# A change to a kernel

A Trainium2 kernel in raw Bass. Each change is traced through the code before it is run; then its result is given, and at the end why.

## The inputs

The reference program's inputs, by name, type and shape:

~~~text
x: float32 [625, 768]
src: int32 [20625]
dst: int32 [20625]
L0_gnn_W: float32 [768, 768]
L0_gnn_b: float32 [768]
L0_ffn_norm1_w: float32 [768]
L0_ffn_norm3_w: float32 [768]
L0_ffn_gate_w: float32 [8, 768]
L0_ffn_w1: float32 [8, 1024, 768]
L0_ffn_b1: float32 [8, 1024]
L0_ffn_w2: float32 [8, 768, 1024]
L0_ffn_b2: float32 [8, 768]
L0_ffn_w3: float32 [8, 1024, 768]
L0_ffn_b3: float32 [8, 1024]
L0_ffn_fc1_w: float32 [2048, 768]
L0_ffn_fc1_b: float32 [2048]
L0_ffn_fc2_w: float32 [768, 2048]
L0_ffn_fc2_b: float32 [768]
L1_gnn_W_fc: float32 [64, 64]
L1_gnn_attn_l: float32 [12, 64]
L1_gnn_attn_r: float32 [12, 64]
L1_gnn_W_res: float32 [64, 64]
L1_ffn_norm_w: float32 [768]
L1_ffn_router_w: float32 [8, 768]
L1_ffn_gate_w: float32 [8, 1536, 768]
L1_ffn_up_w: float32 [8, 1536, 768]
L1_ffn_down_w: float32 [8, 768, 1536]
~~~

## The kernel

This version passes the check below. Parts that the changes do not touch are left out, as marked.

~~~python
import concourse.bass as bass
from concourse import mybir
from contextlib import ExitStack
import struct
F32 = mybir.dt.float32
F16 = mybir.dt.float16
BF16 = mybir.dt.bfloat16
I32 = mybir.dt.int32
ALU = mybir.AluOpType
ACT = mybir.ActivationFunctionType
AX = mybir.AxisListType
T, D, H = 625, 768, 12
HD = D // H
# ... lines 14 to 16 left out
P, NT = 125, 5
# ... lines 18 to 28 left out
NPMAX = NE + (2 * T - NE) // B
NTAB = NPMAX + 1
NS = IS // 128
SPLIT = ((0, 3), (3, 5))
MIXED = (0, 3, 6, 9, 11, 12)
PARTS = (0, 4 * HD, 8 * HD, 11 * HD, D)
RING = 4
WS = 64.0
ROOT = 8.0 ** 0.5
# ... lines 38 to 51 left out
class Phase:
    def __init__(self, sem, name, ic, bias, before):
        self.ic, self.bias, self.n, self.base = ic, bias, B, before
        self.wide = 3 * D
        self.cols = self.wide + (2 if bias else 0)
# ... lines 57 to 74 left out
def bass_gnn_moe_stack(nc, x, src, dst, gnn_w, vecs, gate0, gate1, units0, units_s, units1,
                       bias_out, w_heads, attn_lr, out):
    ctx = ExitStack()
    with ctx:
        def sb(name, shape, dt=F32):
            return ctx.enter_context(nc.sbuf_tensor(name, shape, dt))
        def sem(name):
            return ctx.enter_context(nc.semaphore(name))
        x_slots = nc.dram_tensor("x_slots", [(NTAB + 1) * B, D], F32, kind="Internal").ap()
        y_slots = nc.dram_tensor("y_slots", [(NPMAX + 1) * B, D], F32, kind="Internal").ap()
        steep_d = nc.dram_tensor("steep_d", [3, T], F32, kind="Internal").ap()
# ... lines 86 to 88 left out
        big = sb("big", [128, 7500])
        ext = sb("ext", [128, 6500])
        logs = sb("logs", [P, NT, T])
        mask = sb("mask", [P, NT, T], BF16)
# ... lines 93 to 95 left out
        ident = sb("ident", [128, 128])
# ... lines 97 to 128 left out
        cols = sb("cols", [P, 12, NT])
        a12 = sb("a12", [P, 2, NT, H])
        branch = sb("branch", [P, 2, NT, H])
        region = lambda t, a, n: t[:, a:a + n]
        tD = region(big, 0, KC * T).rearrange("p (c n) -> p c n", c=KC)
        CT = big[0:P, 3750:3750 + NT * T].rearrange("p (t n) -> p t n", t=NT)
        CTD = big[0:PD, 3750:3750 + NT * T].rearrange("p (t n) -> p t n", t=NT)
        absent = z[:, :, :].rearrange("p t d -> p (t d)")[:, 0:NT * T].rearrange("p (t n) -> p t n", t=NT)
        CTh = wl[0:P, :, :].rearrange("p a n -> p (a n)")[:, 2400:2400 + NT * T].rearrange("p (t n) -> p t n", t=NT)
        CTl = wl[0:P, :, :].rearrange("p a n -> p (a n)")[:, 5600:5600 + NT * T].rearrange("p (t n) -> p t n", t=NT)
# ... lines 139 to 142 left out
        xsh = region(big, 0, KC * T // 2).bitcast(F16).rearrange("p (c n) -> p c n", c=KC)
        xsl = region(big, KC * T // 2, KC * T // 2).bitcast(F16).rearrange("p (c n) -> p c n", c=KC)
        junk = [big[0:P, (t * D if t < 4 else 6700):(t * D if t < 4 else 6700) + D] for t in range(NT)]
        yT = region(big, 0, KC * B).rearrange("p (c n) -> p c n", c=KC)
        yrows = region(big, KC * B, 2 * D).rearrange("p (t d) -> p t d", t=2)
        xrows = region(big, 3750, 2 * D).rearrange("p (t d) -> p t d", t=2)
        xTh = region(big, 5286, KC * B // 2).bitcast(F16).rearrange("p (c n) -> p c n", c=KC)
        xTl = region(big, 5814, KC * B // 2).bitcast(F16).rearrange("p (c n) -> p c n", c=KC)
        hh = region(big, 6342, 3 * P).bitcast(F16).rearrange("p (s n) -> p s n", s=2)
        hl = region(big, 6717, 3 * P).bitcast(F16).rearrange("p (s n) -> p s n", s=2)
        bsm = region(big, 7092, 8).rearrange("p (s n) -> p s n", s=RING)
        turned0 = big[0:HALF0 + NE + 1, 3750:3750 + D]
        turned1 = big[0:HALF1, 3750 + D:3750 + 2 * D]
        pick1 = big[0:HALF1, 2592:2592 + T].rearrange("p (t n) -> p t n", t=NT)
        pick0 = ext[0:HALF0 + NE + 1, 5470:5470 + T].rearrange("p (t n) -> p t n", t=NT)
        place0 = big[0:P, 3217:3217 + NT * (HALF0 + NE + 1)].rearrange("p (t n) -> p t n", t=NT)
        place1 = ext[0:P, 6095:6095 + NT * HALF1].rearrange("p (t n) -> p t n", t=NT)
        tbuf = region(big, 7100, 2 * B).rearrange("p (s n) -> p s n", s=2)
        sbuf = region(ext, 4720, 6 * P).rearrange("p (s n) -> p s n", s=2)
        logs16 = logs[:, :, :].rearrange("p t n -> p (t n)").bitcast(F16)
        mask16 = mask[:, :, :].rearrange("p t n -> p (t n)").bitcast(F16)
        rowh = logs16[:, 0:NT * D].rearrange("p (t d) -> p t d", t=NT)
        rowl = [logs16[:, (NT + t) * D:(NT + t + 1) * D] if t < 3 else mask16[:, (t - 3) * D:(t - 2) * D]
                for t in range(NT)]
        place = mask16[:, 2 * D:2 * D + NT * B].rearrange("p (t n) -> p t n", t=NT)
        wg = region(ext, 0, KC * D).rearrange("p (c n) -> p c n", c=KC)
        vst = [(wh if t < 4 else wl)[0:P, :, :].rearrange("p a n -> p (a n)")
               [:, (t % 4) * H * 192:(t % 4 + 1) * H * 192].rearrange("p (h c e) -> p h c e", h=H, c=3)
# ... lines 171 to 177 stand in the diff
        both = sb("both", [128, HD])
        raw32 = raw01[0:P, :, :].rearrange("p a n -> p (a n)")
        wl32 = wl[:, :, :].rearrange("p a n -> p (a n)").bitcast(F32)
        wh32 = wh[:, :, :].rearrange("p a n -> p (a n)").bitcast(F32)
        hot = wl32[:, 0:EU * (TP + TH) // 2].bitcast(F16).rearrange("p (s n) -> p s n", s=EU)
        hot2 = wl32[:, 0:EU * (TP + TH) // 2].rearrange("p (s n) -> p s n", s=EU)
        low_v = wl32[0:PD, 2400:2400 + NT * TH].rearrange("p (t n) -> p t n", t=NT)
        high_r = wh32[0:PD, 0:NT * TH].rearrange("p (t n) -> p t n", t=NT)
        high_v = wh32[0:PD, 1600:1600 + NT * TH].rearrange("p (t n) -> p t n", t=NT)
        prob = raw32[:, 0:NT * T].rearrange("p (s n) -> p s n", s=NT)
        weight = raw32[:, 0:3 * T].rearrange("p (s n) -> p s n", s=3)
        weightT = raw32[:, 3 * T:7 * T].rearrange("p (s n) -> p s n", s=4)
        steep = ext[:, 0:3 * T].rearrange("p (s n) -> p s n", s=3)
        power = wl32[0:P, 0:4 * T].rearrange("p (s n) -> p s n", s=4)
        wcols = wl32[:, 2500:2500 + KC * 132].rearrange("p (c n) -> p c n", c=KC)
        wpair = wl32[:, 3292:3548].rearrange("p (m n) -> p m n", m=2)
        wpairT = wl32[:, 3548:3676]
        attn = raw32[0:2 * H, 7 * T:7 * T + 128]
        attnT = wl32[:, 3676:3700]
        pick = ext[0:H, 2000:2000 + H * P].rearrange("p (h n) -> p h n", h=H)
        values = wh32[0:P, 0:NT * H * (HD + 1)].rearrange("p (t h e) -> p t h e", t=NT, h=H)
        a1T = big[0:H, 3750:4375]
        masked = big[0:P, 4375:4375 + 2 * T].rearrange("p (s n) -> p s n", s=2)
        shiftT = big[0:2 * NT, 5625:5625 + 3 * P].rearrange("p (s n) -> p s n", s=3)
        headT = big[0:HD + 1, 6000:6000 + T]
        headn = big[0:P, 6625:6625 + 2 * NT * HD].rearrange("p (s t e) -> p s t e", s=2, t=NT)
        rows = [[(z, xf)[k][:, t, :] for k in range(2)] for t in range(NT)]
        raw = [raw01[:, 0, :], raw01[:, 1, :], region(ext, 0, 3 * D + 2), region(ext, 2400, 3 * D + 2)]
        iota16 = sb("iota16", [P, TP], F16)
        ps = ctx.enter_context(nc.psum_tensor("ps", [128, 8 * BANK], F32))
        def bank(b, n=1):
            return ps[:, b * BANK:(b + n) * BANK]
        def tiles5(two_banks, parts):
            return two_banks[0:parts, 0:NT * 128].rearrange("p (t n) -> p t n", t=NT)[:, :, 0:P]
        a_row = ps[0:P, 0:T]
        flat_row = ps[0:P, 3 * BANK - 2 * P:3 * BANK - 2 * P + T]
        sumsT = bank(4, 2)[0:HD + 1, 0:T]
        sums = bank(6)[0:P, 0:NT * (HD + 1)].rearrange("p (t e) -> p t e", t=NT)
        shift_ps = bank(7)[0:2 * NT, 0:P]
        def all_heads(t):
            return xw[:, t, :].rearrange("p (h e) -> p h e", h=H)
        def count_banks(g):
            at = (g + 1) % 2 * 4
            b = bank(at, 4)[0:PD, :].rearrange("p (t n) -> p t n", t=4)
            return b[:, :, 0:TH], b[:, 0:2, TH:TH + TQ]
        def score_bank(n, n0=0, n1=T):
            return bank(2 * (n % 2), 2)[0:P, n0:n1]
        def key_blocks(n):
# ... lines 226 to 233 stand in the diff
            return bank((0, 2, 4)[t % 3], 2)[:, 0:KC * 128].rearrange("p (c n) -> p c n", c=KC)[:, :, 0:P]
        def z0_turned(c):
            at = (4 * BANK) + c % 3 * NT * 128
            return ps[:, at:at + NT * 128].rearrange("p (t n) -> p t n", t=NT)[:, :, 0:P]
        def degree_rows():
            return bank(6, 2)[0:P, 0:NT * 128].rearrange("p (t n) -> p t n", t=NT)
        def counts_back(i):
            return bank(6 + i % 2).bitcast(F16)[0:P, 0:NT * 128].rearrange("p (t n) -> p t n", t=NT)[:, :, 0:P]
        def node_sum(t):
            return bank((4, 0, 2, 4, 0)[t], 2)[0:P, 0:D]
        def aggregated(i, n0, n1):
            return bank((i + 1) % 2 * 2, 2)[0:P, n0:n1]
        def residual_bank(t):
            return bank((6, 4, 6, 4, 4)[t], 2)[0:P, 0:D]
        def z_turned(t):
# ... lines 249 to 279 left out
        s_part = sem("s_part")
        s_tp = sem("s_tp")
        s_hmm = sem("s_hmm")
        s_nh = sem("s_node_high")
        s_nl = sem("s_node_low")
        s_deg = sem("s_deg")
        s_agg = sem("s_agg")
        s_aggv = sem("s_aggv")
        s_vh = sem("s_vh")
        s_vl = sem("s_vl")
        s_sides = sem("s_sides")
        s_sidev = sem("s_sidev")
        s_sidea = sem("s_sidea")
        s_wT = sem("s_wT")
        s_wTv = sem("s_wTv")
        s_whi = sem("s_whi")
        s_wlo = sem("s_wlo")
        s_mpv = sem("s_mpv")
        s_mout = sem("s_mout")
        s_mback = sem("s_mback")
        s_mrec = sem("s_mrec")
        s_mfin = sem("s_mfin")
        s_madd = sem("s_madd")
        s_s = sem("s_s")
        s_mx = sem("s_mx")
        s_exp = sem("s_exp")
        s_rd = sem("s_rd")
        s_lg = sem("s_lg")
        s_lge = sem("s_lge")
        s_xrow = sem("s_xrow")
        s_xt = sem("s_xt")
        s_xh = sem("s_xh")
        s_xl = sem("s_xl")
        s_split = sem("s_split")
        s_rest = sem("s_rest")
        s_place = sem("s_place")
        s_tab = sem("s_tab")
        s_shv = sem("s_shv")
# ... lines 318 to 380 left out
        def ffn_sync(sp, ph):
# ... lines 382 to 384 left out
            def load(i, e, u):
# ... lines 386 to 391 left out
                sp.dma_start(raw[u % RING][:, 0:ph.cols], unit).then_inc(ph.raw[u % RING], 16)
# ... lines 393 to 432 left out
        def scalar_steps(act, ph):
            half = ph.n // 2
            def high(i, u):
                unit_loaded(act, ph, i, u)
                act.wait_ge(ph.down, ph.base + i * ph.ic + u + 1)
                if ph.bias:
                    col = raw[u % RING][:, ph.wide:ph.wide + 2]
                    nc.scalar.activation(bsm[:, u % RING, 0:1], col[:, 0:1], ACT.Copy)
                    nc.scalar.activation(bsm[:, u % RING, 1:2], col[:, 1:2], ACT.Copy, scale=WS)
                nc.scalar.activation(wh[:, u % RING, 0:ph.wide], raw[u % RING][:, 0:ph.wide], ACT.Copy,
                                     scale=WS).then_inc(ph.hi, 1)
            def x_high(i, k):
                act.wait_ge(ph.xt, i * 3 + k + 1)
                if ph.bias:
                    ins = nc.scalar.activation(xTh[:, 2 * k:2 * k + 2, 0:ph.n], x_bank(k, ph), ACT.Copy)
                else:
                    for c in range(2):
                        ins = nc.scalar.activation(xTh[:, 2 * k + c, 0:ph.n], x_bank(k, ph)[:, c, :], ACT.Copy,
# ... lines 451 to 462 left out
            def rows_out(i, r, last):
                act.wait_ge(ph.yt, i * 3 + r + 1)
                act.wait_ge(ph.yfree, i + 1)
                nc.scalar.activation(yrows.rearrange("p t d -> p (t d)")[0:half, r * BANK:(r + 1) * BANK],
                                     bank(Y_BANKS[r] if last else 3)[0:half, :], ACT.Copy).then_inc(ph.yr, 1)
            return high, x_high, gate, rows_out
        def ffn_scalar(act, ph, steps, at_last):
            high, x_high, gate, rows_out = steps
            layer = 0 if ph is ph_0 else 1
            def one_pass(i, last):
                for u in range(ph.ic):
# ... lines 474 to 488 left out
                    if u == ph.ic - 3 and last:
                        act.wait_ge(s_pickT, 2 * layer + 1)
                        nc.scalar.activation(pick0, tiles5(bank(6, 2), HALF0 + NE + 1), ACT.Copy).then_inc(s_pick, 1)
                    if u == ph.ic - 2 and last:
                        act.wait_ge(s_pickT, 2 * layer + 2)
                        nc.scalar.activation(pick1, tiles5(bank(6, 2), HALF1), ACT.Copy).then_inc(s_pick, 1)
                act.wait_ge(ph.down, ph.base + (i + 1) * ph.ic + RING)
                act.wait_ge(ph.yt, i * 3 + 3)
                nc.scalar.activation(yT[:, 0:4, :], y_bank(0, 2, ph), ACT.Copy,
# ... lines 498 to 502 left out
            nc.scalar.activation(turned0[0:HALF0, :], bank(4, 2)[0:HALF0, 0:D], ACT.Copy).then_inc(s_turn0, 1)
            act.wait_ge(ph.yt, at_last * 3 + 5)
            nc.scalar.activation(turned1, bank(6, 2)[0:HALF1, 0:D], ACT.Copy).then_inc(s_turn1, 1)
# ... lines 506 to 541 left out
        def ffn_vector(dve, ph, steps, at_last, step, adds):
# ... lines 543 to 569 left out
            def shares_split(layer):
                base_, rel, wsel, at, own = s8[:, 7, 0:1], rs[:, 0:2, :], rs[:, 3, :], rs[:, 2, :], cols[:, 0:2, :]
# ... lines 572 to 594 left out
        def tensor_steps(pe, ph):
            half = ph.n // 2
            def rows_transposed(k):
                for c in range(2):
                    for t in range(2):
                        ins = nc.tensor.transpose(
                            bank(X_BANKS[k])[:, c * 256 + t * half:c * 256 + (t + 1) * half],
                            xrows[0:half, t, (2 * k + c) * 128:(2 * k + c + 1) * 128], ident[0:half, 0:half])
# ... lines 603 to 636 left out
            def out_transposed(i, r, last):
# ... lines 638 to 641 left out
                for b in range(4):
                    t, c = divmod(4 * r + b, KC)
                    ins = nc.tensor.transpose(bank(Y_BANKS[r] if last else 3)[0:half, b * 128:(b + 1) * 128],
                                              yT[:, c, t * half:(t + 1) * half], ident[:, :])
                ins.then_inc(ph.yt, 1)
            return rows_transposed, up, down, out_transposed
        def ffn_tensor(pe, ph, steps, at_last):
# ... lines 649 to 676 left out
            def picks_transposed(half):
                of, n = ((place0, k0), (place1, HALF1))[half]
                for t in range(NT):
                    ins = nc.tensor.transpose(bank(6, 2)[0:n, t * 128:t * 128 + P], of[:, t, 0:n], ident[0:P, 0:P])
# ... lines 681 to 686 left out
            for b, a0, a1 in ((4, 0, HALF0), (6, HALF0, B)):
                for c in range(KC):
                    ins = nc.tensor.transpose(bank(b, 2)[0:a1 - a0, c * 128:(c + 1) * 128], yT[:, c, a0:a1], ident[:, :])
# ... lines 690 to 705 left out
        def _(sp):
# ... lines 707 to 720 left out
            sp.dma_start(x_slots.rearrange("(t p) d -> p t d", p=B // 2),
                         logs[0:B // 2, 0:2, :].rearrange("p t n -> p (t n)")[:, 0:D].unsqueeze(1).to_broadcast([B // 2, 2 * NTAB + 2, D])).then_inc(s_zero, 16)
            sp.dma_start(y_slots[NE * B:(NPMAX + 1) * B, :].rearrange("(t p) d -> p t d", p=B // 2),
                         logs[0:B // 2, 0:2, :].rearrange("p t n -> p (t n)")[:, 0:D].unsqueeze(1).to_broadcast([B // 2, 2 * (NPMAX + 1 - NE), D])).then_inc(s_zero, 16)
            sp.dma_start(y_slots[0:B, :].rearrange("(t p) d -> p t d", p=B // 2),
                         logs[0:B // 2, 0:2, :].rearrange("p t n -> p (t n)")[:, 0:D].unsqueeze(1).to_broadcast([B // 2, 2, D])).then_inc(s_zero, 16)
# ... lines 727 to 736 left out
            for q in range(2):
# ... lines 738 to 740 left out
                sp.dma_start(attn[:, 64 * q:64 * q + 64],
                             attn_lr.rearrange("a (h e) -> (a h) e", e=HD)).then_inc(s_wl, 16)
# ... lines 743 to 757 left out
        def _(pool):
# ... lines 759 to 770 left out
            nc.gpsimd.memset(ident[:, :], 0.0).then_inc(s_const, 1)
            nc.gpsimd.memset(ones[:, :], 1.0).then_inc(s_const, 1)
            pool.wait_ge(s_const, 5)
            nc.gpsimd.affine_select(out=ident[:, :], in_=ident[:, :], compare_op=ALU.not_equal, fill=1.0, base=0,
# ... lines 775 to 808 left out
                pool.wait_ge(s_joined, NT + 2 * t + 1)
                nc.gpsimd.tensor_tensor(xres[:, t, :], xres[:, t, :], z[:, t, :], ALU.add).then_inc(s_joined, 1)
            def rows_joined():
                for t in range(NT):
                    row_joined(t)
            pool.wait_ge(s_logs, 2)
            nc.gpsimd.tensor_tensor(logs[:, :, :], logs[:, :, :], absent, ALU.subtract).then_inc(s_logs, 1)
            def weight_low(n):
                pool.wait_ge(s_whi, n + 1)
                nc.gpsimd.tensor_tensor(pT[:, 1, n % (2 * NT), :, :], key_blocks(n), pT[:, 0, n % (2 * NT), :, :],
                                        ALU.subtract).then_inc(s_wlo, 1)
            def head_joined(h):
                pool.wait_ge(s_mfin, h + 1)
                at = z[:, :, h * HD:(h + 1) * HD]
                nc.gpsimd.tensor_tensor(at, at, outn, ALU.add).then_inc(s_madd, 1)
# ... lines 824 to 830 stand in the diff
            fence(pool, F_MHA)
            scatter(0, xf)
            pool.wait_ge(s_tab, 1)
            ffn_pool(pool, ph_0, last_pass(pool), lambda: None)
            gather()
            pool.wait_ge(s_turn0, 1)
            nc.gpsimd.memset(wcols[:, :, 128:132], 0.0).then_inc(s_fold, 1)
            nc.gpsimd.memset(wpair, 0.0).then_inc(s_fold, 1)
            def head_added(h):
                pool.wait_ge(s_gout, h + 1)
                at = z[:, :, h * HD:(h + 1) * HD]
                nc.gpsimd.tensor_tensor(at, at, headn[:, h % 2, :, :], ALU.add).then_inc(s_gadd, 1)
            for h in range(H):
                for t in range(NT):
                    pool.wait_ge(s_pow, h * NT + t + 1)
# ... lines 846 to 858 left out
        def _(act):
# ... lines 860 to 864 left out
            def squares(g, t):
                own = slice(PARTS[g], PARTS[g + 1])
                nc.scalar.activation(junk[t][:, own], z[:, t, own], ACT.Square,
                                     accum_out=st[:, t, g, 0:1]).then_inc(s_part, 1)
            def rows_high(half):
                act.wait_ge(s_tp, 3 * half + 3)
                for c in range(3 * half, 3 * half + 3):
                    nc.scalar.activation(xsh[:, c, :].rearrange("p (t n) -> p t n", t=NT), z0_turned(c), ACT.Copy)\
                        .then_inc(s_nh, 1)
            def node_high(t):
                act.wait_ge(s_hmm, t + 1)
                nc.scalar.activation(hth[:, t, :], node_sum(t), ACT.Copy, scale=rs[:, 3, t:t + 1]).then_inc(s_nh, 1)
            def upper_counts(g):
# ... lines 878 to 881 left out
                nc.scalar.activation(high_r[:, 0:4, :], main, ACT.Copy, scale=1.0 / FIELD,
                                     bias=ROUND).then_inc(s_high, 1)
                nc.scalar.activation(high_r[:, 4, :].rearrange("p (a n) -> p a n", a=2), tail, ACT.Copy,
                                     scale=1.0 / FIELD, bias=ROUND).then_inc(s_high, 1)
                act.wait_ge(s_high, 3 * g + 2)
                nc.scalar.activation(high_v[:, :, :], high_r[:, :, :], ACT.Copy, bias=-ROUND).then_inc(s_high, 1)
# ... lines 888 to 893 left out
            nc.scalar.activation(st[:, :, 1, 0], st[:, :, 0, 0], ACT.Copy, scale=-1.0 / D).then_inc(s_part, 1)
# ... lines 895 to 899 left out
            for c in range(KC):
                nc.scalar.activation(wgh[:, c, :], wg[:, c, :], ACT.Copy, scale=WS).then_inc(s_nh, 1)
# ... lines 902 to 917 left out
            nc.scalar.activation(CTh, CT, ACT.Copy).then_inc(s_nh, 1)
# ... lines 919 to 930 left out
            def heads_high(t, h0, h1):
                for s in (0, 2):
                    nc.scalar.activation(vst[t][:, h0:h1, s, :], all_heads(t)[:, h0:h1, :], ACT.Copy,
# ... lines 934 to 947 left out
                    heads_high(t, 0, 1)
            def side_out(h):
                act.wait_ge(s_sides, 2 * h + 2)
                nc.scalar.activation(sides[:, 1, h % 2, :].rearrange("p (t n) -> p t n", t=NT), side_bank(1), ACT.Copy).then_inc(s_sidea, 1)
            def weights(n):
                h, t = divmod(n, NT)
                act.wait_ge(s_mx, n + 1)
                if n >= 3:
                    act.wait_ge(s_wT, 2 * n - 4)
                if t == 0 and h >= 2:
                    act.wait_ge(s_mrec, h - 1)
                nc.scalar.activation(weight[0:P, n % 3, :], score_bank(n), ACT.Exp, bias=cols[:, h % 2, t:t + 1],
                                     accum_out=cols[:, 2 + h % 2, t:t + 1]).then_inc(s_exp, 1)
            def weight_high(n):
                act.wait_ge(s_wTv, 2 * n + 2)
# ... lines 963 to 973 stand in the diff
                h, t = divmod(n, NT)
                weights(n)
                if n == 0:
# ... lines 977 to 984 stand in the diff
                    side_out(h + 1)
                if h in (6, 10):
                    if t == 0:
                        act.wait_ge(s_madd, h - 2)
                    squares((h - 6) // 4, t)
            weight_high(H * NT - 1)
            act.wait_ge(s_madd, H - 1)
# ... lines 992 to 998 stand in the diff
                nc.scalar.activation(xsh[:, :, t * P:(t + 1) * P], turned_rows(t), ACT.Copy).then_inc(s_xh, 1)
            def chances(layer):
                act.wait_ge(s_lge, layer + 1)
                e9 = sm[:, 14:16].rearrange("p a t e -> p (a t e)")[:, 0:NT * (NE + 1)]
                nc.scalar.activation(e9, e9, ACT.Exp, scale=1.0 / WS).then_inc(s_sel, 1)
            def shared_high(j):
                act.wait_ge(ph_0.raw[j % RING], 16 * (j // RING) + 16)
                act.wait_ge(ph_0.down, j + 1)
                nc.scalar.activation(bsm[:, j % RING, 0:1], raw[j % RING][:, 2 * D:2 * D + 1], ACT.Copy)
                nc.scalar.activation(wh[:, j % RING, 0:2 * D], raw[j % RING][:, 0:2 * D], ACT.Copy,
                                     scale=WS).then_inc(ph_0.hi, 1)
            def shared_gate(j):
                n = (SPLIT[j // NS][1] - SPLIT[j // NS][0]) * P
                act.wait_ge(ph_0.up, j + 1)
                act.wait_ge(ph_0.hi, j + 1 + RING)
                nc.scalar.activation(sbuf[:, j % 2, 0:n], shared_up(j)[:, 0:n], ACT.Silu, bias=bsm[:, j % RING, 0:1],
                                     scale=1.0 / WS).then_inc(ph_0.silu, 1)
            def row_scaled(t):
                if t == 0:
                    act.wait_ge(s_var, count["sq"] + 1)
                nc.scalar.activation(xf[:, t, :], xf[:, t, :], ACT.Copy, scale=rs[:, 3, t:t + 1]).then_inc(s_xrow, 1)
# ... lines 1020 to 1057 left out
            nc.scalar.activation(pick, ident[0:H, 0:H].unsqueeze(2).to_broadcast([H, H, P]), ACT.Copy)
            act.wait_ge(s_wl, 16 * 6)
            nc.scalar.activation(wcols[:, :, 0:128], wpair[:, 0:1, :].to_broadcast([128, KC, 128]), ACT.Copy)
            def root_part(t0, t1):
                count["sq"] += 1
                act.wait_ge(s_var, count["sq"])
                nc.scalar.activation(rs[:, 1, t0:t1], rs[:, 0, t0:t1], ACT.Sqrt).then_inc(s_sq, 1)
            root_part(0, 4)
            act.wait_ge(s_fold, 3)
            nc.scalar.activation(wpairT, bank(6)[:, 0:128], ACT.Copy)
            nc.scalar.activation(wcol[:, :], bank(6)[:, 160:160 + KC], ACT.Copy)
            nc.scalar.activation(attnT, bank(6)[:, 128:128 + 2 * H], ACT.Copy).then_inc(s_fold, 1)
# ... lines 1070 to 1072 left out
            for q in range(2):
                ins = nc.scalar.activation(to[64 * q:64 * q + 64, q], folded[64 * q:64 * q + 64, q], ACT.Copy)
            ins.then_inc(s_fold, 1)
            for t in range(NT):
# ... lines 1077 to 1079 left out
                nc.scalar.activation(tD[:, :, t * P:(t + 1) * P], z_turned(t), ACT.Copy).then_inc(s_zTa, 1)
            def residual_out(t):
                act.wait_ge(s_res, t + 1)
                nc.scalar.activation(z[:, t, :], residual_bank(t), ACT.Copy).then_inc(s_fta, 1)
# ... lines 1084 to 1090 left out
            def shift_out(h):
# ... lines 1092 to 1095 left out
                nc.scalar.activation(shiftT[:, h % 3, :], shift_ps, ACT.Copy).then_inc(s_shTa, 1)
            def sums_out(h):
# ... lines 1098 to 1100 left out
                nc.scalar.activation(headT, sumsT, ACT.Copy).then_inc(s_sumT, 1)
            def head_out(h):
# ... lines 1103 to 1105 left out
                for t in range(NT):
                    ins = nc.scalar.activation(headn[:, h % 2, t, :], sums[:, t, 0:HD], ACT.Copy,
                                               scale=cols[:, 9 + h % 2, t:t + 1])
# ... lines 1109 to 1130 left out
            def row_split(t):
                act.wait_ge(s_xrow, NT + t + 1)
                nc.scalar.activation(rowh[:, t, :], z[:, t, :], ACT.Copy).then_inc(s_split, 1)
# ... lines 1134 to 1149 left out
        def _(dve):
# ... lines 1151 to 1198 left out
            step(nc.vector.tensor_scalar(hot[96:128, :, ROWS:TP],
                                         ident[96:128, P:P + 1].unsqueeze(2).to_broadcast([32, EU, TP - ROWS]),
# ... lines 1201 to 1222 left out
            def upper_added(g):
                to, of = CTD[:, :, TH - 1:T], high_v[:, :, 0:T - TH + 1]
# ... lines 1225 to 1247 left out
                    if g and j == j0 + 3:
                        lower_added(g - 1)
                    if g == len(GROUPS) - 1 and j == j0 + 5:
                        rows_low(0)
                    if j == 6:
                        row_roots_asked()
                    if j == 7:
                        rows_shifted()
            g = len(GROUPS) - 1
            rows_low(1)
            for c in range(KC):
                dve.wait_ge(s_nh, NH_W + c + 1)
                nc.vector.scalar_tensor_tensor(out=wgl[:, c, :], in0=wg[:, c, :], scalar=WS, in1=wgh[:, c, :],
                                               op0=ALU.mult, op1=ALU.subtract).then_inc(s_nl, 1)
            lower_counts(g)
            upper_added(g)
            lower_added(g)
            nc.vector.tensor_copy(ident16[:, :], ident[:, :])
            for a in range(2):
                nc.vector.tensor_scalar(both[64 * a:64 * a + 64, :], ident[64 * a:64 * a + 64, 64 * a:64 * a + 64],
                                        ROOT, None, ALU.mult)
            dve.wait_ge(s_small, 48)
            step(nc.vector.tensor_scalar(upto[:, :, :], upto[:, :, :], 0.0, None, ALU.is_ge))
            gates_split(0)
            dve.wait_ge(s_deg, 1)
            nc.vector.tensor_scalar(rs[:, 0, :], degree_rows()[:, :, PD - 1], 1.0, None, ALU.add).then_inc(s_var, 1)
            dve.wait_ge(s_vec[0], 16)
            dve.wait_ge(s_vec[1], 16)
            nc.vector.tensor_tensor(xres[:, 0, :], xres[:, 0, :], vec[:, 0, :], ALU.add)
            root_of(dinv[:, :])
            step(nc.vector.tensor_scalar(rs[:, 3, :], dinv[:, :], 1.0 / WS, None, ALU.mult))
            step(nc.vector.tensor_tensor(rs[:, 2, :], rs[:, 3, :], dinv[:, :], ALU.mult))
            nc.vector.memset(dot[0:1, 0:1], 0.0).then_inc(s_var, 1)
            step(nc.vector.tensor_tensor(xres[:, 1, :], xres[:, 1, :], vec[:, 0, :], ALU.add))
            def node_low(t):
                dve.wait_ge(s_nh, NH_H[t] + 1)
                nc.vector.scalar_tensor_tensor(out=htl[:, t, :], in0=node_sum(t), scalar=rs[:, 3, t:t + 1],
                                               in1=hth[:, t, :], op0=ALU.mult, op1=ALU.subtract).then_inc(s_nl, 1)
                nc.vector.scalar_tensor_tensor(out=xres[:, t, :], in0=node_sum(t), scalar=rs[:, 2, t:t + 1],
# ... lines 1287 to 1327 left out
            def heads_low(t, h0, h1):
                nc.vector.scalar_tensor_tensor(out=vst[t][:, h0:h1, 1, :], in0=all_heads(t)[:, h0:h1, :],
                                               scalar=pair[:, 2, t, 1:2], in1=vst[t][:, h0:h1, 0, :], op0=ALU.mult,
# ... lines 1331 to 1337 left out
            for t in range(NT):
# ... lines 1339 to 1368 left out
                nc.vector.tensor_scalar(tmp[:, 1:2], inv[:, 1:2], 1.0 / ROOT, None, ALU.mult)
# ... lines 1370 to 1375 left out
                elif more_:
                    row_weighted_1(t + 1, 0, HD)
# ... lines 1378 to 1382 left out
                if h >= 2:
                    dve.wait_ge(s_s, (h - 1) * NT)
                nc.vector.tensor_copy(sides[:, 0, h % 2, :].rearrange("p (t n) -> p t n", t=NT), side_bank(0)).then_inc(s_sidev, 1)
            def top(n):
                h, t = divmod(n, NT)
                dve.wait_ge(s_s, n + 1)
                nc.vector.tensor_reduce(cols[:, h % 2, t:t + 1], score_bank(n), AX.X, ALU.max,
                                        negate=True).then_inc(s_mx, 1)
            def weights_out(n):
                if n >= 4:
                    dve.wait_ge(s_wlo, n - 3)
                for k, blocks in enumerate(block_banks()):
                    dve.wait_ge(s_wT, 2 * n + k + 1)
                    nc.vector.tensor_copy(weightT[0:P, n % 4, 3 * P * k:(3 + 2 * k) * P], blocks).then_inc(s_wTv, 1)
            def sums_inverted(h):
# ... lines 1398 to 1408 stand in the diff
            row_weighted_1(NT - 1, HD, D)
            masked_counts(NT - 1)
            for n in range(H * NT):
                h, t = divmod(n, NT)
                top(n)
                if n == 1:
                    for k in (NT - 2, NT - 1):
                        dve.wait_ge(s_vh, 2 * k + 5)
# ... lines 1417 to 1431 stand in the diff
                return ins
# ... lines 1433 to 1442 stand in the diff
            step(row_weighted(PARTS[3], D))
            fence(dve, F_MHA)
            bc = lambda a: a.unsqueeze(2).to_broadcast([P, NT, NE])
            per_t = lambda a: a.unsqueeze(1).to_broadcast([P, NT, NE])
            flat = lambda a, n: a.rearrange("p a t e -> p (a t e)")[:, 0:n]
            lgs, eq, oh, sel, lg2 = sm[:, 0], sm[:, 1], sm[:, 2:4], sm[:, 4], sm[:, 5]
            slot0, slot, prod, rev = sm[:, 6], sm[:, 7], sm[:, 10:12], cst8[:, 0]
            held = flat(sm[:, 8:10], (NT + 1) * NE).rearrange("p (t e) -> p t e", e=NE)
            more = flat(prod, 3 * NE).rearrange("p (e k) -> p e k", k=3)
            upper_ = flat(sm[:, 12:14], NE * NE).rearrange("p (e f) -> p e f", e=NE)
            e9 = flat(sm[:, 14:16], NT * (NE + 1)).rearrange("p (t e) -> p t e", e=NE + 1)
            rel = sm[:, 5].rearrange("p t e -> p (t e)")[:, 0:2 * NT].rearrange("p (k t) -> p k t", k=2)
            tops, best = rs[:, 0:2, :], rs[:, 2, :]
            rank = bank(7)[0:P, 128:128 + NT * NE].rearrange("p (t e) -> p t e", t=NT)
            counts = bank(7)[0:P, 128 + NT * NE:128 + (NT + 1) * NE]
# ... lines 1458 to 1499 left out
            def passes_counted(layer):
                dve.wait_ge(s_rk, layer + 1)
                step(nc.vector.tensor_tensor(more, counts.unsqueeze(2).to_broadcast([P, NE, 3]), over[:, :, :],
                                             ALU.is_gt))
                step(nc.vector.tensor_reduce(s8[:, 1, :], more, AX.X, ALU.add))
                step(nc.vector.tensor_tensor(upper_, s8[:, 1:2, :].to_broadcast([P, NE, NE]), upto[:, :, :], ALU.mult))
                step(nc.vector.tensor_reduce(s8[:, 4, :], upper_, AX.X, ALU.add))
                step(nc.vector.tensor_tensor(s8[:, 5, :], s8[:, 4, :], s8[:, 1, :], ALU.subtract))
            def slots():
# ... lines 1509 to 1514 left out
                step(nc.vector.tensor_tensor(prod, oh, slot.unsqueeze(1).to_broadcast([P, 2, NT, NE]), ALU.mult))
# ... lines 1516 to 1528 left out
            def table():
                at = 4
                step(nc.vector.tensor_tensor(tabf[:, 1, :, :], s8[0:1, at:at + 1, :].to_broadcast([1, NTAB, NE]),
# ... lines 1532 to 1622 left out
            def roots_asked(t0, t1):
                for t in range(t0, t1):
                    ins = nc.vector.bn_aggr(mv[:, t, :], st[:, t, 0:2, :].rearrange("p a b -> p (a b)"))
                step(ins)
                nc.vector.tensor_scalar(rs[:, 0, t0:t1], mv[:, t0:t1, 1], 1e-5, None, ALU.add).then_inc(s_var, 1)
            def roots_of(t0, t1):
                count["sq"] += 1
                dve.wait_ge(s_sq, count["sq"])
                var, root_, tmp, inv = (rs[:, k, t0:t1] for k in range(4))
# ... lines 1632 to 1636 left out
                for t in range(t0, t1):
# ... lines 1638 to 1657 left out
            for t in range(NT):
                dve.wait_ge(s_ft, t + 1)
                for b in range(2):
                    at = (4 + 2 * (t % 2) + b) * BANK
                    three = ps[0:P, at:at + 3 * 132].rearrange("p (c n) -> p c n", c=3)
                    nc.vector.tensor_copy(
                        values[:, t, 6 * b:6 * b + 6, 0:HD].rearrange("p (c q) e -> p c q e", c=3),
# ... lines 1665 to 1671 left out
            nc.vector.memset(values[:, :, :, HD:HD + 1], 1.0)
# ... lines 1673 to 1675 left out
            step(nc.vector.tensor_tensor(gates[:, 1, :, :], gates[:, 1, :, :],
                                         wcol[:, :].unsqueeze(2).to_broadcast([128, KC, NE]), ALU.mult))
            gates_split(1)
            def edge_top(h, t):
# ... lines 1680 to 1684 left out
                nc.vector.tensor_tensor_reduce(out=masked[:, n % 2, :], in0=a_row, in1=mask[:, t, :],
                                               scale=1.0, scalar=-1e28, op0=ALU.add, op1=ALU.max,
                                               accum_out=cols[:, h % 3, t:t + 1]).then_inc(s_gm, 1)
            def shifts(h):
                a2 = a12[:, 1, :, h]
                both_ = cols[:, 5 + 2 * (h % 2):7 + 2 * (h % 2), :]
                dve.wait_ge(s_gm, h * NT + NT)
                nc.vector.tensor_tensor(cols[:, 3, :], cols[:, h % 3, :], a2, ALU.add).then_inc(s_gseq, 1)
                dve.wait_ge(s_gseq, h * 2 + 1)
                nc.vector.scalar_tensor_tensor(out=cols[:, 4, :], in0=cols[:, 3, :], scalar=0.2, in1=cols[:, 3, :],
# ... lines 1695 to 1698 left out
                nc.vector.tensor_tensor(both_[:, 0, :], a2, cols[:, 4, :], ALU.subtract)
                nc.vector.scalar_tensor_tensor(out=both_[:, 1, :], in0=a2, scalar=0.2, in1=cols[:, 4, :],
# ... lines 1701 to 1711 left out
            def sums_inverted(h):
# ... lines 1713 to 1715 left out
                nc.vector.tensor_scalar(cols[:, 11, :], sums[:, :, HD], 1e-37, None, ALU.max).then_inc(s_gz, 1)
                dve.wait_ge(s_gz, h + 1)
                nc.vector.reciprocal(cols[:, 9 + h % 2, :], cols[:, 11, :]).then_inc(s_grec, 1)
            def mixed(q):
                own = slice(MIXED[q] * HD, MIXED[q + 1] * HD)
# ... lines 1721 to 1724 left out
            def mixed_stats(q):
                own = slice(MIXED[q] * HD, MIXED[q + 1] * HD)
# ... lines 1727 to 1729 left out
            def last_mixed():
                own = slice((H - 1) * HD, D)
                last = headn[:, (H - 1) % 2, :, :]
                dve.wait_ge(s_gadd, H - 2)
                step(nc.vector.tensor_tensor(last, sums[:, :, 0:HD], cols[:, 9 + (H - 1) % 2, :].unsqueeze(2)
                                             .to_broadcast([P, NT, HD]), ALU.mult))
# ... lines 1736 to 1806 left out
        def _(pe):
            def rows_transposed_0(half):
                for c in range(3 * half, 3 * half + 3):
                    for t in range(NT):
                        ins = nc.tensor.transpose(z0_turned(c)[:, t, :], z[:, t, c * 128:(c + 1) * 128], ident[0:P, 0:P])
# ... lines 1812 to 1863 left out
            for i in range(NT):
                ins = nc.tensor.transpose(degree_rows()[:, i, 0:PD], CTD[:, NT - 1, i * P:(i + 1) * P],
                                          ident[0:PD, 0:PD])
# ... lines 1867 to 1905 left out
            def sides_transposed(h):
                for s in range(2):
                    if h:
                        pe.wait_ge(s_wTv, 2 * (h * NT - 3) + s - 1)
                    for t in range(NT):
# ... lines 1911 to 1916 left out
                        ins = nc.tensor.transpose(side_bank(s)[:, t, :],
                                                  vst[t][:, h, s:s + 2, :].rearrange("p c e -> p (c e)"),
                                                  ident16[0:P, 0:P])
                    ins.then_inc(s_sides, 1)
            def scores(n):
# ... lines 1922 to 1928 left out
                for n0, n1 in ((0, BANK), (BANK, T)):
# ... lines 1930 to 1933 left out
                ins.then_inc(s_s, 1)
            def weights_transposed(n):
                h, t = divmod(n, NT)
                pe.wait_ge(s_exp, n + 1)
                for k, blocks in enumerate(block_banks()):
                    if n:
                        pe.wait_ge(s_wTv, 2 * n - 1 + k)
                    if t == 2 and h + 1 < H:
                        pe.wait_ge((s_sidev, s_sidea)[k], h + 2)
                    if t == 0 and n < NT:
                        pe.wait_ge((s_sidev, s_sidea)[k], 1)
                    for b in range(3 - k):
                        at = 3 * k + b
                        ins = nc.tensor.transpose(blocks[:, b * P:(b + 1) * P],
                                                  weight[0:P, n % 3, at * P:(at + 1) * P], ident[0:P, 0:P])
# ... lines 1949 to 1972 stand in the diff
                h, t = divmod(n, NT)
                if n + 1 < H * NT:
                    scores(n + 1)
                if 1 <= n <= H * NT:
                    weights_transposed(n - 1)
                if t == 2 and h + 1 < H:
# ... lines 1979 to 1989 stand in the diff
                if t >= 3:
                    pe.wait_ge(s_xl, layer * NT + t - 2)
                for c in range(KC):
                    ins = nc.tensor.transpose(turned_rows(t)[:, c, :], of[:, t, c * 128:(c + 1) * 128], ident[0:P, 0:P])
                ins.then_inc(s_xt, 1)
            def logits(layer, t):
                pe.wait_ge(s_xl, layer * NT + t + 1)
                for c in range(KC):
                    for part in (xsh, xsl):
                        ins = nc.tensor.matmul(bank(7)[0:P, t * 2 * NE:(t + 1) * 2 * NE], part[:, c, t * P:(t + 1) * P],
                                               g16[:, layer, c, :], start=c == 0 and part is xsh,
                                               stop=c == KC - 1 and part is xsl)
                if t == NT - 1:
                    ins.then_inc(s_lg, 1)
            def ranks(layer):
# ... lines 2005 to 2010 left out
            def shared_first(j):
                t0, t1 = SPLIT[j // NS]
                n = (t1 - t0) * P
                pe.wait_ge(ph_0.lo, j + 1 + RING)
                pe.wait_ge(ph_0.h, j + 1)
                if j % NS == 0:
                    pe.wait_ge(s_xl, t1)
                if j == NS + 2:
                    pe.wait_ge(s_shv, 1)
                for c in range(KC):
                    w_ = slice(c * 128, (c + 1) * 128)
                    for k, (l_, r_) in enumerate(((wh, xsh), (wh, xsl), (wl, xsh))):
                        ins = nc.tensor.matmul(shared_up(j)[:, 0:n], l_[:, j % RING, w_], r_[:, c, t0 * P:t1 * P],
                                               start=c == 0 and k == 0, stop=c == KC - 1 and k == 2)
                ins.then_inc(ph_0.up, 1)
            def shared_second(j):
                t0, t1 = SPLIT[j // NS]
# ... lines 2028 to 2031 left out
                for t in range(t0, t1):
                    own = slice((t - t0) * P, (t - t0 + 1) * P)
# ... lines 2034 to 2065 left out
            nc.tensor.transpose(bank(6)[:, 0:128], wpair[:, 0, :], ident[:, :])
            nc.tensor.transpose(bank(6)[:, 160:160 + KC], wrow[:, :], ident[0:KC, 0:KC])
            nc.tensor.transpose(bank(6)[:, 128:128 + 2 * H], attn, ident[0:2 * H, 0:2 * H]).then_inc(s_fold, 1)
            pe.wait_ge(s_fold, 4)
            nc.tensor.matmul(bank(7)[:, 0:2 * H], wpairT, attnT, start=True, stop=True).then_inc(s_fold, 1)
            def z_transposed(t):
# ... lines 2072 to 2076 left out
                for c in range(KC):
                    ins = nc.tensor.transpose(z_turned(t)[:, c, :], z[:, t, c * 128:(c + 1) * 128], ident[0:P, 0:P])
# ... lines 2079 to 2104 left out
            for t in range(NT):
                ins = nc.tensor.transpose(bank(4, 2)[0:H, t * 128:t * 128 + P], a12[:, 0, t, :], ident[0:P, 0:P])
            ins.then_inc(s_a1t, 1)
            def source_row(h):
                if h:
                    pe.wait_ge(s_gm, h * NT)
                for n0, n1 in ((0, BANK), (BANK, T)):
# ... lines 2112 to 2114 left out
            def shifts_transposed(h):
# ... lines 2116 to 2118 left out
                nc.tensor.transpose(shift_ps, cols[:, 5 + 2 * (h % 2):7 + 2 * (h % 2), :]
                                    .rearrange("p a t -> p (a t)"), ident[0:P, 0:P]).then_inc(s_shT, 1)
# ... lines 2121 to 2128 left out
            def head_chunk(h, t):
# ... lines 2130 to 2132 left out
                for n0, n1 in ((0, BANK), (BANK, T)):
# ... lines 2134 to 2136 left out
            def head_back(h):
# ... lines 2138 to 2140 left out
                for t in range(NT):
                    ins = nc.tensor.transpose(sums[:, t, :], headT[:, t * P:(t + 1) * P],
                                              ident[0:HD + 1, 0:HD + 1])
# ... lines 2144 to 2196 left out
def kernel(x, src, dst, L0_gnn_W, L0_gnn_b, L0_ffn_norm1_w, L0_ffn_norm3_w, L0_ffn_gate_w, L0_ffn_w1, L0_ffn_b1,
# ... lines 2198 to 2218 left out
    arrays = {
        "x": np.asarray(x), "src": np.asarray(src), "dst": np.asarray(dst), "gnn_w": np.asarray(L0_gnn_W),
        "vecs": np.stack([np.asarray(v) for v in (L0_gnn_b, L0_ffn_norm1_w, L0_ffn_norm3_w, L1_ffn_norm_w)]),
        "gate0": np.asarray(L0_ffn_gate_w).T, "gate1": np.asarray(L1_ffn_router_w).T,
# ... lines 2223 to 2227 left out
        "w_heads": np.stack([np.asarray(L1_gnn_W_fc).T, np.asarray(L1_gnn_W_res).T], 1),
# ... lines 2229 to 2234 left out
    result = nc.dram_tensor("out_0", (T, D), F32, kind="ExternalOutput").ap()
# ... lines 2236 to 2238 left out
~~~

## The check

Each version is built for the chip and then run in the instruction-level simulator with its race detector on. The run must end, and the outputs must be finite and agree with the reference within bounds. A version can fail by a data race, a semaphore race, a deadlock, NaN or inf, wrong values, a read of memory that it has not written, or a refusal by the build. The simulator fills memory that was never written with NaN and refuses most reads of bytes that still belong to an earlier tile.

## Change 1, to the kernel above

~~~diff
--- before.py
+++ after.py
@@ -171,7 +171,6 @@
                for t in range(NT)]
         sides = region(big, 3840, 1250).bitcast(F16).rearrange("p (s q n) -> p s q n", s=2, q=2)
         xw = ext[0:P, 0:NT * D].rearrange("p (t d) -> p t d", t=NT)
-        outT = region(big, 5715, T)
         outn = big[0:P, 6340:6340 + NT * HD].rearrange("p (t e) -> p t e", t=NT)
         pT = ext[0:P, 0:6250].bitcast(F16).rearrange("p (s q k n) -> p s q k n", s=2, q=2 * NT, k=NT)
         ident16 = sb("ident16", [128, 128], F16)
@@ -226,8 +225,8 @@
             return weightT[0:P, n % 4, :].rearrange("p (k n) -> p k n", k=NT)
         def block_banks():
             return bank(4)[0:P, 0:3 * P], bank(5)[0:P, 0:2 * P]
-        def weighted_tiles():
-            return bank(6, 2)[:, 0:NT * 128].rearrange("p (t n) -> p t n", t=NT)[:, :, 0:P]
+        def weighted(h):
+            return bank(6 + h % 2)[0:P, 0:NT * HD].rearrange("p (t e) -> p t e", t=NT)
         def side_bank(s):
             return bank(4 + s).bitcast(F16)[:, 0:NT * 128].rearrange("p (t n) -> p t n", t=NT)[:, :, 0:P]
         def turned_rows(t):
@@ -824,7 +823,7 @@
             for n in range(1, H * NT):
                 weight_low(n - 1)
                 h, t = divmod(n, NT)
-                if t == 3 and h >= 2:
+                if t == 1 and h >= 2:
                     head_joined(h - 2)
             weight_low(H * NT - 1)
             head_joined(H - 2)
@@ -963,11 +962,6 @@
                 if n >= 2 * NT:
                     act.wait_ge(s_mpv, n - 2 * NT + 1)
                 nc.scalar.activation(pT[:, 0, n % (2 * NT), :, :], key_blocks(n), ACT.Copy).then_inc(s_whi, 1)
-            def sum_out(h):
-                act.wait_ge(s_mpv, h * NT + NT)
-                if h:
-                    act.wait_ge(s_mback, h)
-                nc.scalar.activation(outT.rearrange("p (t n) -> p t n", t=NT), weighted_tiles(), ACT.Copy).then_inc(s_mout, 1)
             side_out(0)
             heads_high(NT - 2, 1, H)
             for n in range(H * NT):
@@ -977,8 +971,6 @@
                     heads_high(NT - 1, 1, H)
                 if n in (1, 2):
                     row_out(NT - 3 + n)
-                if t == 3 and h:
-                    sum_out(h - 1)
                 if n:
                     weight_high(n - 1)
                 if t == 2 and h + 1 < H:
@@ -992,7 +984,6 @@
             for t in range(NT):
                 squares(2, t)
             nc.scalar.activation(early[:, :], least[:, :], ACT.Sqrt)
-            sum_out(H - 1)
             fence(act, F_MHA)
             def row_high(layer, t):
                 act.wait_ge(s_xt, layer * NT + t + 1)
@@ -1398,11 +1389,11 @@
                 dve.wait_ge(s_exp, h * NT + NT)
                 nc.vector.reciprocal(cols[:, 4 + h % 2, :], cols[:, 2 + h % 2, :]).then_inc(s_mrec, 1)
             def fin(h):
-                dve.wait_ge(s_mback, h + 1)
+                dve.wait_ge(s_mpv, h * NT + NT)
                 dve.wait_ge(s_mrec, h + 1)
                 if h:
                     dve.wait_ge(s_madd, h)
-                nc.vector.tensor_tensor(outn, bank(7)[0:P, 128:128 + NT * HD].rearrange("p (t e) -> p t e", t=NT),
+                nc.vector.tensor_tensor(outn, weighted(h),
                                         cols[:, 4 + h % 2, :].unsqueeze(2).to_broadcast([P, NT, HD]), ALU.mult)\
                     .then_inc(s_mfin, 1)
             side_out(0)
@@ -1417,15 +1408,14 @@
                         heads_low(k, 1, H)
                 if n:
                     weights_out(n - 1)
-                if t == 1 and h >= 2:
-                    fin(h - 2)
+                if t == NT - 1 and h:
+                    fin(h - 1)
                 if t == 2 and h + 1 < H:
                     side_out(h + 1)
                 if t == 1 and h:
                     sums_inverted(h - 1)
             weights_out(H * NT - 1)
             sums_inverted(H - 1)
-            fin(H - 2)
             def row_weighted(n0, n1):
                 for t in range(NT):
                     ins = nc.vector.tensor_tensor(xf[:, t, n0:n1], z[:, t, n0:n1], vec[:, 0, n0:n1], ALU.mult)
@@ -1433,10 +1423,12 @@
             dve.wait_ge(s_vec[0], 32)
             dve.wait_ge(s_madd, H - 1)
             row_weighted(0, PARTS[3])
-            dve.wait_ge(s_mback, H)
+            dve.wait_ge(s_mrec, H)
             for t in range(NT):
+                if t in (0, NT - 1):
+                    dve.wait_ge(s_mpv, (H - 1) * NT + (NT - 1 if t == 0 else NT))
                 ins = nc.vector.scalar_tensor_tensor(
-                    out=z[:, t, PARTS[3]:D], in0=bank(7)[0:P, 128 + t * HD:128 + (t + 1) * HD],
+                    out=z[:, t, PARTS[3]:D], in0=weighted(H - 1)[:, t, :],
                     scalar=cols[:, 4 + (H - 1) % 2, t:t + 1], in1=z[:, t, PARTS[3]:D], op0=ALU.mult, op1=ALU.add)
             ins.then_inc(s_madd, 1)
             dve.wait_ge(s_madd, H)
@@ -1949,24 +1941,14 @@
                     ins.then_inc(s_wT, 1)
             def tile_weighted(n):
                 h, t = divmod(n, NT)
-                if t == 0 and h:
-                    pe.wait_ge(s_mout, h)
-                if t == NT - 1 and h:
-                    pe.wait_ge(s_mfin, h)
+                if t == 0 and h >= 2:
+                    pe.wait_ge(s_mfin, h - 1)
                 pe.wait_ge(s_wlo, n + 1)
                 for k in range(NT):
-                    v = vst[k][:, h, 0:2, :].rearrange("p c e -> p (c e)")
-                    for s in range(2):
-                        ins = nc.tensor.matmul(weighted_tiles()[:, t, :], v, pT[:, s, n % (2 * NT), k, :],
-                                               start=k == 0 and s == 0, stop=k == NT - 1 and s == 1)
+                    for a, b in ((0, 0), (0, 1), (1, 0)):
+                        ins = nc.tensor.matmul(weighted(h)[:, t, :], pT[:, a, n % (2 * NT), k, :], vst[k][:, h, b, :],
+                                               start=k == a == b == 0, stop=k == NT - 1 and a == 1)
                 ins.then_inc(s_mpv, 1)
-            def sum_back(h, t0, t1):
-                pe.wait_ge(s_mout, h + 1)
-                for t in range(t0, t1):
-                    ins = nc.tensor.matmul(bank(7)[0:P, 128 + t * HD:128 + (t + 1) * HD], outT[:, t * P:(t + 1) * P],
-                                           both[:, :], start=True, stop=True)
-                if t1 == NT:
-                    ins.then_inc(s_mback, 1)
             sides_transposed(0)
             scores(0)
             for n in range(H * NT + 3):
@@ -1979,11 +1961,6 @@
                     sides_transposed(h + 1)
                 if n >= 3:
                     tile_weighted(n - 3)
-                if t == NT - 1 and h:
-                    sum_back(h - 1, 0, 3)
-                if t == 0 and h >= 2:
-                    sum_back(h - 2, 3, NT)
-            sum_back(H - 1, 0, NT)
             fence(pe, F_MHA)
             def rows_turned(layer, of, t):
                 pe.wait_ge(s_xrow, layer * NT + t + 1)
~~~

### Trace

1. The hunks in order.
   - `outT` (a region of `big`) is deleted.
   - `weighted_tiles()` on banks 6-7, `[128, 5, 125]`, becomes `weighted(h)` on bank `6 + h % 2`, `[125, 5, 64]`.
   - Pool: `head_joined(h - 2)` moves from t == 3 to t == 1.
   - Scalar: `sum_out` and its calls go, and with them the `s_mout` increments and the waits on `s_mback`.
   - Vector: `fin` waits on `s_mpv` and reads `weighted(h)`; `fin(h - 1)` now runs at t == 4; the closing `fin(H - 2)` goes.
   - Vector tail: the last head is read from `weighted(H - 1)` with two `s_mpv` waits.
   - Tensor: `tile_weighted` swaps its operands, uses three products and waits on `s_mfin`; `sum_back` and its calls go.

2. Shape and legality of the matmul. The new stationary operand is `pT[:, a, n % (2 * NT), k, :]`, 125 keys by 125 queries, fp16. The moving operand is `vst[k][:, h, b, :]`, 125 keys by 64, fp16. The output `weighted(h)[:, t, :]` is 125 queries by 64. `NT * HD` is 320 fp32, 1280 bytes, inside one 2 KiB bank. Contraction is over keys of block k, which both operands hold in their partitions. This closes.

3. Are three products enough? The old moving pair s = 0, 1 against the high and low columns of `vst` gave four products. The dropped one is low times low, a second-order fp16 remainder. `start=k == a == b == 0` is true only at k = 0, a = 0, b = 0, and `stop` holds at k = 4, a = 1, the last matmul. Accumulation of one tile is contiguous on the PE, so the next tile's start clears the bank's bits only after the previous group is complete. The Trainium skill's PSUM page says that such a start clears bits, not data, so tiles 0-3 keep their values. This closes.

4. Do the waits close a cycle? Take h = 2.
   - PE trip n = 13 issues `tile_weighted(10)`, which waits `s_mfin >= 1`, made by `fin(0)` at DVE trip n = 9.
   - `fin(0)` needs `s_mpv >= 5`, from `tile_weighted(4)` at PE trip 7. That needs `s_wlo >= 5`, from `weight_low(4)`, fed by `weight_high(4)` at ACT trip 5.
   - All of these are earlier trips.

   Middle, h = 6: `fin(5)` at DVE trip 34 needs `s_mpv >= 30` (tile 29 at PE trip 32) and `s_madd >= 5`. The fifth join is `head_joined(4)` at Pool trip 31, needing `s_mfin >= 5`, from `fin(4)` at DVE trip 29.

   Last: `fin(10)` is at DVE trip 59 and needs `s_mpv >= 55`, from tile 54 at PE trip 57. `head_joined(10)` follows the Pool loop. ACT's `act.wait_ge(s_madd, h - 2)` at h = 6 asks for 4, joined by Pool trip 26, and at h = 10 asks for 8, joined by Pool trip 46. No cycle appears.

5. Reuse of banks and buffers. Head h uses the bank of head h-2. `pe.wait_ge(s_mfin, h - 1)` at t == 0 means that `fin(h - 2)` has read it. `outn` is rewritten by `fin(h)` only after `s_madd >= h`. The reciprocal that `fin(h - 1)` reads comes from `sums_inverted(h - 1)` at t == 1 of the same trip group, and `dve.wait_ge(s_mrec, h + 1)` inside `fin` covers it. The `pT` ring is still guarded by `act.wait_ge(s_mpv, n - 2 * NT + 1)`. These close.

6. The vector tail. For t = 0 the wait is `s_mpv >= 55 + 4 = 59`, and for t = 4 it is 60. Reads of tiles 0-3 of `weighted(11)`, bank 7, start when tile 58 is complete. Tile 59 writes columns 256-319 of the same bank 7. Does anything order those? `s_madd >= 11` implies `weight_low(59)` is done, since Pool runs it before `head_joined(10)`, but that only allows tile 59 to start; it does not prove it finished. The bytes are disjoint, but the PSUM page counts a PE write and a VectorE read of one bank and quadrant at the same time as a collision. In time, five `row_weighted` operations of 704 columns sit in between on VectorE, against 15 short matmuls. So the conflict is possible but not forced. It stays open as a risk.

7. What did the removed `sum_back` compute besides the turn? Its moving operand was `both[:, :]`, filled by
   `nc.vector.tensor_scalar(both[64 * a:64 * a + 64, :], ident[...], ROOT, None, ALU.mult)`.
   `outT` held 64 rows from the high values and 64 from the low ones, so the product was ROOT times (high + low), with `ROOT = 8.0 ** 0.5`, about 2.828. The old `fin` then multiplied by the reciprocal of the weight sum.

8. Is ROOT applied anywhere in the new path? The new `fin` takes `weighted(h)` times `cols[:, 4 + h % 2, :]`. That column is `nc.vector.reciprocal(cols[:, 4 + h % 2, :], cols[:, 2 + h % 2, :])`, an unchanged line, and `cols[:, 2 + h % 2]` is the plain `accum_out` of the Exp. The tail uses the same scalar. The matmul multiplies by `pT`, a split copy of the weights without scale, and by `vst`, whose filling no hunk alters.

9. Was ROOT needed? `nc.vector.tensor_scalar(tmp[:, 1:2], inv[:, 1:2], 1.0 / ROOT, None, ALU.mult)` divides the row scale, and `heads_low` uses a column of `pair` that appears to be this one. `vst` serves the score operands as well, where two factors 1/ROOT make the division by 8. Even if that link is not taken, the passing version multiplied the same sums by ROOT and the new one does not. Every attention output of heads 0 to 11 is therefore smaller by 2.828 before it is added to `z`.

10. Could later normalisation hide it? `z` holds the residual, and `nc.gpsimd.tensor_tensor(at, at, outn, ALU.add)` adds the shrunken part, so the mixture changes and not just its length. The row statistics, the routing and the experts all follow from this `z`. Nothing becomes infinite: the sums and reciprocals are as before.

11. Weighing. The lost factor ROOT is certain on every schedule. The bank 7 overlap in the tail is only possible, and if the race detector judges whole banks by order alone it would be met before the outputs are compared. The ordering, shape and bank-reuse checks otherwise close. The forecast is that the run ends with finite outputs that are wrong through the missing ROOT, with a bank conflict as second candidate.

Verdict before the run: it gives wrong values (chance of passing: 4 in 100).

### Result

The version failed with a data race.

~~~text
PsumBankConflict: PSUM bank conflict (core 0): DVE READ(ps) and the earlier PE WRITE(ps) both use PSUM bank 7, partitions 0-31, and nothing orders them: the earlier instruction is PE instruction #2940 and engine DVE is only synchronized with PE instructions through #2925.
Prior Instruction I-9905 :  PE Matmult out=[dt.float32@ps_set+3840:[[4096, 125], [1, 64]]] in=[dt.float16@wl_set+2112:[[9216, 125], [1, 64]], dt.float16@ext_set+12375:[[13000, 125], [1, 125]]] start_tensor_calc=False stop_tensor_calc=True tile_size=(128, 128) tile_position=(0, 0)  update:S[s_mpv]++1
Current Instruction I-4372 : DVE TensorScalarPtr wait:S[s_mpv]>=59 out=[dt.float32@z_set+704:[[3840, 125], [1, 64]]] in=[dt.float32@ps_set+3584:[[4096, 125], [1, 64]], dt.float32@cols_set+25:[[60, 125], [1, 1]], dt.float32@z_set+704:[[3840, 125], [1, 64]]] op0=AluOpType.mult reverse0=False op1=AluOpType.add reverse1=False apply_transpose=False is_tensor_scalar_addr=False is_scalar_tensor_tensor=True is_tensor_tensor_scan=False negate_second_output=False 
~~~

## Trying a fix

Step 6 left this bank 7 conflict open: the VectorE read waits `s_mpv` >= 59, which synchronises PE through #2925, while tile 59's last matmul is #2940. The repair must await the whole bank. Steps 7-9 also found a lost `ROOT`; scaling each weight sum by `1.0 / ROOT` restores it for both readers.

~~~diff
--- before.py
+++ after.py
@@ -1388,4 +1388,5 @@
             def sums_inverted(h):
                 dve.wait_ge(s_exp, h * NT + NT)
+                step(nc.vector.tensor_scalar(cols[:, 2 + h % 2, :], cols[:, 2 + h % 2, :], 1.0 / ROOT, None, ALU.mult))
                 nc.vector.reciprocal(cols[:, 4 + h % 2, :], cols[:, 2 + h % 2, :]).then_inc(s_mrec, 1)
             def fin(h):
@@ -1425,7 +1426,6 @@
             row_weighted(0, PARTS[3])
             dve.wait_ge(s_mrec, H)
+            dve.wait_ge(s_mpv, H * NT)
             for t in range(NT):
-                if t in (0, NT - 1):
-                    dve.wait_ge(s_mpv, (H - 1) * NT + (NT - 1 if t == 0 else NT))
                 ins = nc.vector.scalar_tensor_tensor(
                     out=z[:, t, PARTS[3]:D], in0=weighted(H - 1)[:, t, :],
~~~

Waiting for 60 puts all writes of `weighted(H - 1)` before its first read. The in-place scaling follows `s_exp`, and the next Exp into that column waits for `s_mrec`, so its reuse stays guarded. The reciprocal then carries `ROOT` into `fin` and the tail. The body of `step` is left out; it likely orders the scaling before the reciprocal. Remaining risks are that helper, the dropped low product and an ordering hidden by the first stop. Chance of passing: 84 in 100.

The patched version passed the check.

The pass confirms an accepted order in bank 7 and outputs within bounds; a chip was not tried. The wait for 60 cures the conflict but gives up reading tiles 0-3 beside tile 59. "The repair must await the whole bank" is too strong: only accesses that share a bank and quadrant need an order, so the last tile could also be placed in another bank that is free by then. `ROOT` could as well scale the reciprocals. The forecast guessed at `step`, and neither hunk was run alone.

## Why change 1 failed

What decides is a wait between two engines on one bank and quadrant, not the columns: the Trainium skill's PSUM page says that disjoint columns of one bank and quadrant still collide. In the passing kernel `dve.wait_ge(s_mback, H)` stood before the whole loop, after the last `sum_back` matmul.

The second fault follows another rule: a removed matmul takes with it the factor in its operand. `both` had supplied `ROOT`, so each reader of the sums needs it once by another way.

A chip is exposed too: it does not arbitrate, so an overlap in time raises `PSUM_COLLISION` and can spoil the read. Whether the five `row_weighted` operations would always outlast tile 59 is not run.

The trace in hindsight. Step 6 found the pair and the rule, then step 11 ranked it second. Step 6 argued from time: "the conflict is possible but not forced". What decides is whether a wait orders the two, and none did on any schedule; the step had already said that `s_madd >= 11` only lets tile 59 start. The conflict is met in the attention tail, before any output is compared.

Steps 7 and 8 are borne out by the code: `ROOT` was lost. That `vst` holds values divided by `ROOT`, as step 9 takes it, rests on lines left out. The patched version puts it back by scaling each weight sum before its reciprocal, which serves `fin` and the tail alike. That the failing version would give wrong values is not run.

To carry over. When one engine reads early tiles of a PSUM bank while another may still write a later tile there, check the order by bank and quadrant rather than by column, and expect a missing order to be reported before any wrong value in the outputs.
